# A change to a kernel

A Trainium2 kernel in raw Bass. Each change is traced through the code before it is run; then its result is given, and at the end why.

## The inputs

From the reference program:

~~~python
kernel_name = 'mk_macaron_d1_jaxref_r4_e17090'
_drawn_inputs = setup_inputs
def setup_inputs(seed: int=0):
    np.random.seed(seed)
    _w = jnp.asarray
    def _L0_attn_setup():
        import jax, jax.numpy as jnp
        import numpy as np
        H = 16
        def _alibi_slopes(n):
            start = 2.0 ** (-2.0 ** (-(np.log2(n) - 3)))
            return np.array([start * start ** i for i in range(n)], dtype=np.float32)
        key = jax.random.key(seed)
        ks = jax.random.split(key, 6)
        B, L, C = (2, 512, 256)
        scale = 0.02
        return {'q': jax.random.normal(ks[0], (B, L, C), dtype=jnp.float32), 'Wq': jax.random.normal(ks[1], (C, C), dtype=jnp.float32) * scale, 'Wk': jax.random.normal(ks[2], (C, C), dtype=jnp.float32) * scale, 'Wv': jax.random.normal(ks[3], (C, C), dtype=jnp.float32) * scale, 'Wo': jax.random.normal(ks[4], (C, C), dtype=jnp.float32) * scale, 'bo': jax.random.normal(ks[5], (C,), dtype=jnp.float32) * scale}
    _L0_attn_in = _L0_attn_setup()
    def _L0_ffn_setup():
        import jax, jax.numpy as jnp
        import numpy as np
        DIM = 256
        HIDDEN = 768
        SCALE = 1.0 / 127.0
        def _dequant(w_int, dtype):
            return w_int.astype(dtype) * jnp.asarray(SCALE, dtype)
        key = jax.random.key(seed)
        k_x, k_g, k_u, k_d = jax.random.split(key, 4)
        x = jax.random.normal(k_x, (4, 512, DIM), dtype=jnp.float32)
        w_gate = jax.random.randint(k_g, (HIDDEN, DIM), -127, 128, dtype=jnp.int32)
        w_up = jax.random.randint(k_u, (HIDDEN, DIM), -127, 128, dtype=jnp.int32)
        w_down = jax.random.randint(k_d, (DIM, HIDDEN), -127, 128, dtype=jnp.int32)
        return {'x': x, 'w_gate': w_gate, 'w_up': w_up, 'w_down': w_down}
    _L0_ffn_in = _L0_ffn_setup()
    _d = {'L0_attn_q': _L0_attn_in['q'], 'L0_attn_Wq': _L0_attn_in['Wq'], 'L0_attn_Wk': _L0_attn_in['Wk'], 'L0_attn_Wv': _L0_attn_in['Wv'], 'L0_attn_Wo': _L0_attn_in['Wo'], 'L0_attn_bo': _L0_attn_in['bo'], 'L0_ffn_w_gate': _L0_ffn_in['w_gate'], 'L0_ffn_w_up': _L0_ffn_in['w_up'], 'L0_ffn_w_down': _L0_ffn_in['w_down']}
    _x0 = _d['L0_attn_q']
    _d['L0_attn_q'] = jax.random.normal(jax.random.fold_in(jax.random.key(seed), 1), (8, 512, 256), dtype=_x0.dtype)
    del _x0
    return _d
def setup_inputs(seed=0):
    import zlib
    import numpy as np
    out = dict(_drawn_inputs(seed))
    spreads = {}
    factors = {'L0_attn_Wq': 35.652,
     'L0_attn_Wk': 35.332,
     'L0_attn_Wv': 34.73,
     'L0_attn_Wo': 34.803,
     'L0_attn_bo': 64.0}
    for name, (base, spread) in spreads.items():
        noise = np.random.default_rng([zlib.crc32(name.encode()), seed]).standard_normal(out[name].shape)
        drawn = base * np.exp(spread * noise) if base else spread * noise
        out[name] = jnp.asarray(drawn.astype(out[name].dtype))
    for name, factor in factors.items():
        out[name] = (out[name] * factor).astype(out[name].dtype)
    return out
~~~

## The kernel

This version passes the check below. Parts that the changes do not touch are left out, as marked.

~~~python
from contextlib import ExitStack
import numpy as np
import concourse.bass as bass
from concourse import mybir
F32 = mybir.dt.float32
F32R = mybir.dt.float32r
I32 = mybir.dt.int32
ALU = mybir.AluOpType
ACT = mybir.ActivationFunctionType
P = 128
B, L, C = 8, 512, 256
H, D = 16, 16
FF = 768
TT = L // P
KC = C // P
FT = FF // P
QH = 4
NQ = H // QH
STEPS = 2 * TT
SEG = 64
NSEG = L // SEG
ROW_BIAS = 4 * D
ROW_MAX = ROW_BIAS + 4 * NSEG
ROWS = ROW_MAX + 2
# ... lines 25 to 31 left out
def slopes():
    start = 2.0 ** (-2.0 ** (-(np.log2(H) - 3)))
    return np.array([start * start ** i for i in range(H)], dtype=np.float32)
def hi_lo(a):
    a = np.asarray(a, np.float32)
    u = a.view(np.uint32)
    hi = ((u + 0x7FF + ((u >> 12) & 1)) & np.uint32(0xFFFFF000)).view(np.float32)
    return hi, a - hi
def tables():
    s = slopes()
    pos = np.arange(L, dtype=np.float64)
    centre = SEG * np.arange(NSEG) + (SEG - 1) / 2
    inside = (np.arange(L)[None, :] // SEG) == np.arange(NSEG)[:, None]
    one = inside.astype(np.float32)
    off = np.where(inside, pos[None, :] - centre[:, None], 0.0).astype(np.float32)
    qb = np.zeros((4 * NSEG, H, L), np.float32)
    for h in range(H):
        a_hi, a_lo = hi_lo(one * s[h])
# ... lines 50 to 53 left out
    kb = np.concatenate([dist, dist, sign, sign, np.ones((2, L), np.float32)])
    j, i = np.arange(P)[:, None], np.arange(P)[None, :]
    t = SEG * (i // SEG) + (SEG - 1) / 2
    over = (i // SEG == j // SEG) & ((i > t) == (j > t)) & (np.abs(i - t) > np.abs(j - t))
    excess = np.where(over, 2.0 * np.abs(i - j), 0.0)
# ... lines 59 to 88 stand in the diff
MAX_LEAD = 28
def spread_tiles():
    weights = []
    for n in range(NQ):
        for s in range(STEPS):
            half = WEIGHTS[FILLS[n, s].split("_")[0][:-1]] / 2 if (n, s) in FILLS else 0
            weights.append((WEIGHT_SCORES, half, half, WEIGHT_VALUES if s % 2 else 0))
    whole, done, made, out = sum(map(sum, weights)), 0.0, 0, []
    for step in weights:
        counts = []
        for w in step:
            done += w
            until = int(MAX_TILES * done / whole + 1e-6)
            counts.append(until - made)
            made = until
        out.append(counts)
# ... lines 105 to 124 stand in the diff
        def sem(name):
            return ctx.enter_context(nc.semaphore(name))
        cursor = [-(-nc.sbuf_base // 32) * 32]
        def sb(name, shape, dt=F32, at=None):
            size = 4 * int(np.prod(shape[1:]))
            offset = cursor[0] if at is None else at
            if at is None:
                cursor[0] += -(-size // 32) * 32
            assert offset + size <= nc.sbuf_usable_end
            return nc.alloc_sbuf_tensor_at(name, shape, dt, offset=offset)
        def here():
            return cursor[0]
        x_sb = sb("x_sb", [P, B * TT * C])
        wgu_r = sb("wgu_r", [P, KC, 2 * FF], F32R, at=here())
        wgu = sb("wgu", [P, KC, 2 * FF])
        wdn_r = sb("wdn_r", [P, FT, C], F32R, at=here())
        wdn = sb("wdn", [P, FT, C])
        wqkv = sb("wqkv", [P, 2, KC, 3 * C], F32R)
        wo = sb("wo", [P, 2, KC, C], F32R)
        bo = sb("bo", [P, C])
        eye = sb("eye", [P, P])
        diag = sb("diag", [P, H, P])
        q_aug = sb("q_aug", [P, H, L], F32R)
        wgu_i = sb("wgu_i", [P, KC, 2 * FF], I32, at=here())
        wdn_i = sb("wdn_i", [P, FT, C], I32, at=here() + 4 * KC * 2 * FF)
        k_aug = sb("k_aug", [P, H, L], F32R)
        v_aug = sb("v_aug", [P, TT, H, 2 * D])
        xn = sb("xn", [P, TT, C])
        xnt = sb("xnt", [P, 2, KC, L], F32R)
        row_max = sb("row_max", [P, 2, TT, QH])
        max_in = sb("max_in", [P, TT, 2 * QH])
        den = sb("den", [P, TT, QH, 1])
        stats = sb("stats", [P, TT, 6])
        mean_var = sb("mean_var", [P, TT, 2])
        var = sb("var", [P, TT])
        rstd = sb("rstd", [P, TT])
# ... lines 161 to 166 stand in the diff
        hid_r = sb("hid_r", [P, 2, FT, L], F32R)
        gated = sb("gated", [P, 2, L])
        w_att = sb("w_att", [P, KC, 4 * C])
        cursor[0] = own
        probs = sb("probs", [P, 2, QH, L])
        parts = sb("parts", [P, 2, 2, 2, L], F32R)
        v_new = sb("v_new", [P, TT, C])
        heads_t = sb("heads_t", [P, L])
# ... lines 175 to 180 stand in the diff
        misc_tiles = misc.rearrange("p (t c) -> p t c", t=2)
        x_in = [sem(f"x_loaded{b}") for b in range(B)]
        gu_in, dn_in, eye_in, watt_in, att_in, aug_in, stored = (
            sem(n) for n in ("gu_in", "dn_in", "eye_in", "watt_in", "att_in", "aug_in", "stored"))
        w_ready, w_seen, w_reduced, beyond_ready = (sem(n) for n in ("w_ready", "w_seen", "w_reduced", "beyond_ready"))
        watt_hi, watt_ready, w_general = sem("watt_hi"), sem("watt_ready"), sem("w_general")
        ln_step, xn_ready = sem("ln_step"), sem("xn_ready")
# ... lines 188 to 194 stand in the diff
        parts_out = sem("parts_out")
        max_moved = sem("max_moved")
        st_done, exp_done, fixed = sem("st_done"), sem("exp_done"), sem("fixed")
        pv_done, heads_t_ready, den_ready, v_ready = (sem(n) for n in ("pv_done", "heads_t_ready", "den_ready", "v_ready"))
        block = ctx.enter_context(nc.Block())
        def wait(eng, s, value):
            if not (isinstance(value, int) and value <= 0):
                eng.wait_ge(s, value)
        def turns(eng, body):
            body(0)
            with eng.Fori(1, B - 1) as b:
                body(b)
            body(B - 1)
        def first(b):
            return isinstance(b, int) and b == 0
        def last(b):
            return isinstance(b, int) and b == B - 1
        def fills_of(b):
            return FIRST_FILLS if first(b) else LAST_FILLS if last(b) else ALL_FILLS
        def x_of(b, tile, n=1):
            at = b * (TT * C) + tile * C
            return x_sb[:, bass.ds(at, n * C)]
        def fill_parts(b, name):
            base = name.split("_")[0]
            seq = b + 1 if name.endswith("_next") else b - 1 if name.endswith("_prev") else b
            return seq, base[:-1], int(base[-1])
        @block.sync
        def _(sp):
            sp.dma_start(x_sb[:, 0:TT * C], d_x[0]).then_inc(x_in[0], 16)
            sp.dma_start(wgu_i[:], d_wgu.rearrange("(k p) n -> p k n", p=P)).then_inc(gu_in, 16)
            sp.dma_start(eye[:], d_eye).then_inc(eye_in, 16)
            sp.dma_start(wdn_i[:], d_wdn.rearrange("(k p) n -> p k n", p=P)).then_inc(dn_in, 16)
            for b in range(1, B):
                sp.dma_start(x_sb[:, b * TT * C:(b + 1) * TT * C], d_x[b]).then_inc(x_in[b], 16)
                if b == 1:
                    sp.dma_start(w_att[:], d_watt.rearrange("(k p) n -> p k n", p=P)).then_inc(watt_in, 16)
            sp.dma_start(bo[:], d_bo.to_broadcast([P, C])).then_inc(att_in, 16)
            sp.dma_start(diag[:], d_diag).then_inc(att_in, 16)
            def put_parts(half):
                sp.dma_start(d_parts[half], parts[:, half, :, :, :].rearrange("p a b t -> p (a b t)").bitcast(F32)
                             ).then_inc(parts_out, 16)
            def get_rows(quad, count):
                sp.wait_ge(parts_out, 16 * count)
                half = quad // 2
                these = slice(QH * (quad % 2), QH * (quad % 2 + 1))
                for rep in range(2):
                    for part in range(2):
                        for is_k, aug, r in ((0, q_aug, (2 * rep + part) * D), (1, k_aug, (2 * part + rep) * D)):
                            src = d_parts[half].rearrange("(h d) (a b t) -> d h a b t", d=D, a=2, b=2)
                            sp.dma_start(aug[r:r + D, quad * QH:(quad + 1) * QH, :].bitcast(F32),
                                         src[:, these, is_k, part, :]).then_inc(aug_done[quad], 16)
            def move_max(quad, made):
                sp.wait_ge(drained, made + 1)
                for part in range(2):
# ... lines 249 to 255 stand in the diff
            move_max(0, fill_no(-1, "max0_next"))
            def turn(b):
                for n in range(NQ):
                    if n + 1 < NQ:
                        move_max(n + 1, fill_no(b, f"max{n + 1}"))
                    elif not last(b):
# ... lines 262 to 268 stand in the diff
            turns(sp, turn)
            def store(b):
                sp.wait_ge(ffn[1]["y_used"], 2 * b + 2)
                sp.dma_start(d_out[b], x_of(b, 0, TT)).then_inc(stored, 16)
            for b in range(B):
                store(b)
            sp.wait_ge(stored, 16 * B)
        @block.gpsimd
        def _(pool):
            pool.wait_ge(w_seen, 3)
# ... lines 279 to 290 stand in the diff
                    pool.wait_ge(s["hid_hi"], FT * b + f + 1)
                    nc.gpsimd.tensor_tensor(hid_r[:, 1, f, :], hid[:, f % 2, :], hid_r[:, 0, f, :].bitcast(F32),
                                            ALU.subtract).then_inc(s["hid_lo"], 1)
            turns(pool, lambda b: split_hidden(0, b))
            def place_v(b, quad):
                nc.gpsimd.tensor_copy(
# ... lines 297 to 302 stand in the diff
            pool.wait_ge(att_in, 16 * 2)
            def add_bo(b):
                pool.wait_ge(xn_ready, TT * (B + b) + TT)
                for tile in range(TT):
                    nc.gpsimd.tensor_tensor(x_of(b, tile), x_of(b, tile), bo[:], ALU.add).then_inc(bo_added, 1)
            add_bo(0)
            def turn(b):
                for n in range(NQ):
                    for s in range(STEPS):
                        kt, pair = s // 2, s % 2
                        g = b * (NQ * STEPS) + n * STEPS + s
                        if (n, s) == (0, 3) and not first(b):
                            pool.wait_ge(pv_done, b * (NQ * TT))
                        if (n, s) == (3, 0) and not last(b):
                            pool.wait_ge(pv_done, b * (NQ * TT) + 2 * TT)
                            pool.wait_ge(drained, fill_no(b, "v1_next") + 1)
                        if (n, s) == (3, 4) and not last(b):
                            pool.wait_ge(pv_done, b * (NQ * TT) + 3 * TT)
                        pool.wait_ge(exp_done, g + 1)
                        tile = probs[:, kt % 2, 2 * pair:2 * pair + 2, kt * P:(kt + 1) * P]
                        nc.gpsimd.tensor_tensor(tile, tile, diag[:, n * QH + 2 * pair:n * QH + 2 * pair + 2, :],
                                                ALU.mult).then_inc(fixed, 1)
                        if (n, s) == (0, 3):
                            place_v(b, 3)
                        if not last(b):
                            if (n, s) == (1, 0):
                                add_bo(b + 1)
                            if (n, s) == (3, 0):
                                place_v(b + 1, 0)
# ... lines 332 to 338 stand in the diff
            def ffn_turn(w, b):
                s = ffn[w]
                def hidden_hi(f):
                    act.wait_ge(s["hid_ready"], FT * b + f + 1)
                    if f == 0:
                        wait(act, s["y_done"], 2 * b)
                    nc.scalar.copy(hid_r[:, 0, f, :], hid[:, f % 2, :]).then_inc(s["hid_hi"], 1)
                for f in range(FT):
                    act.wait_ge(s["gate_done"], FT * b + f + 1)
                    wait(act, s["hid_ready"], FT * b + f - 1)
                    nc.scalar.activation(gated[:, f % 2, :], ps[:, gate_at + f % 2, :], ACT.Silu, scale=DEQ
# ... lines 350 to 355 left out
            def turned(w, b):
                s = ffn[w]
                for k in range(KC):
                    act.wait_ge(s["turned"], 2 * b + k + 1 - 2 * w)
                    nc.scalar.copy(xnt[:, 0, k, :], ps[:, turn_at + k, :]).then_inc(s["xnt_hi"], 1)
            act.wait_ge(dn_in, 16)
            nc.scalar.copy(wdn_r[:], wdn_i[:]).then_inc(w_ready, 1)
            turned(0, 0)
            act.wait_ge(watt_in, 16)
            nc.scalar.copy(wqkv[:, 0, :, :], w_att[:, :, 0:3 * C]).then_inc(watt_hi, 1)
            nc.scalar.copy(wo[:, 0, :, :], w_att[:, :, 3 * C:4 * C]).then_inc(watt_hi, 1)
            turns(act, lambda b: ffn_turn(0, b))
# ... lines 368 to 384 stand in the diff
                    nc.scalar.copy(v_new[:, 2 * part:2 * part + 2, :], misc_tiles).then_inc(drained, 1)
                elif kind == "max":
# ... lines 387 to 394 stand in the diff
                act.wait_ge(pv_done, (quad_no + 1) * TT)
                nc.scalar.copy(heads_t[:, :], pv).then_inc(heads_t_ready, 1)
            def turn(b):
                for n in range(NQ):
                    for s in range(STEPS):
                        kt, pair = s // 2, s % 2
                        quad_no = b * NQ + n
# ... lines 402 to 404 left out
                        at = scores_at + 2 * pair
                        nc.scalar.activation(probs[:, kt % 2, 2 * pair:2 * pair + 2, :], ps[:, at:at + 2, :],
# ... lines 407 to 409 left out
                        name = FILLS.get((n, s))
                        if name in fills_of(b):
                            drain(b, name)
            turns(act, turn)
            take_heads(B * NQ - 1)
            for name in TAIL_FILLS:
                drain(B, name)
            turns(act, lambda b: ffn_turn(1, b))
        @block.vector
        def _(dve):
            def ln_stats(no, b, tile):
                nc.vector.bn_stats(stats[:, tile, :], x_of(b, tile)).then_inc(ln_step, 1)
# ... lines 422 to 424 left out
            def ln_links(no, which):
                for link in which:
                    dve.wait_ge(ln_step, no * LN_OPS + 2 * TT + link)
                    if link == 0:
                        ins = nc.vector.tensor_scalar(var[:, :], mean_var[:, :, 1], EPS, None, ALU.add)
                    elif link == 1:
                        ins = nc.vector.tensor_scalar(rstd[:, :].bitcast(I32), var[:, :].bitcast(I32), 1, None,
                                                      ALU.logical_shift_right)
                    elif link == 2:
                        ins = nc.vector.tensor_scalar(rstd[:, :].bitcast(I32), rstd[:, :].bitcast(I32), -1.0, MAGIC,
                                                      ALU.mult, ALU.add)
                    elif link % 3 == 0:
                        ins = nc.vector.scalar_tensor_tensor(newton[:, :], rstd[:, :], -0.5, rstd[:, :],
                                                             ALU.mult, ALU.mult)
                    elif link % 3 == 1:
                        ins = nc.vector.tensor_tensor(newton[:, :], newton[:, :], var[:, :], ALU.mult)
                    else:
                        ins = nc.vector.scalar_tensor_tensor(rstd[:, :], newton[:, :], 1.5, rstd[:, :],
                                                             ALU.add, ALU.mult)
                    ins.then_inc(ln_step, 1)
            def ln_apply(no, b, tiles):
                for tile in tiles:
                    dve.wait_ge(ln_step, (no + 1) * LN_OPS)
                    nc.vector.tensor_scalar(xn[:, tile, :], x_of(b, tile), mean_var[:, tile, 0:1],
                                            rstd[:, tile:tile + 1], ALU.subtract, ALU.mult).then_inc(xn_ready, 1)
# ... lines 450 to 455 left out
            def turned(w, b):
                s = ffn[w]
                for k in range(KC):
                    dve.wait_ge(s["xnt_hi"], 2 * b + k + 1 - 2 * w)
                    nc.vector.tensor_tensor(xnt[:, 1, k, :], ps[:, turn_at + k, :], xnt[:, 0, k, :].bitcast(F32),
                                            ALU.subtract).then_inc(s["xnt_ready"], 1)
            def ffn_turn(w, b):
                s = ffn[w]
                then = (2 * w * B + b + 1, b + 1) if not last(b) else (B, 0) if w == 0 else None
                for f in range(FT):
# ... lines 466 to 471 left out
                    nc.vector.scalar_tensor_tensor(hid[:, f % 2, :], ps[:, up_at + f % 2, :], DEQ, gated[:, f % 2, :],
                                                   ALU.mult, ALU.mult).then_inc(s["hid_ready"], 1)
# ... lines 474 to 482 left out
                for j in range(2):
                    dve.wait_ge(s["y_done"], 2 * b + j + 1)
                    nc.vector.scalar_tensor_tensor(x_of(b, 2 * j, 2), ps[:, y_at + j, :], 0.5 * DEQ, x_of(b, 2 * j, 2),
                                                   ALU.mult, ALU.add).then_inc(s["y_used"], 1)
# ... lines 487 to 509 left out
            nc.vector.tensor_tensor(wqkv[:, 1, :, :], w_att[:, :, 0:3 * C], wqkv[:, 0, :, :].bitcast(F32),
                                    ALU.subtract).then_inc(watt_ready, 1)
            nc.vector.tensor_tensor(wo[:, 1, :, :], w_att[:, :, 3 * C:4 * C], wo[:, 0, :, :].bitcast(F32),
                                    ALU.subtract).then_inc(watt_ready, 1)
            for b in range(1, B):
                dve.wait_ge(x_in[b], 16)
            turns(dve, lambda b: ffn_turn(0, b))
            dve.wait_ge(ffn[0]["y_used"], 2 * B)
            def row_maxima(b, start, stop):
                for k in range(start, stop):
# ... lines 520 to 526 left out
                    if u == 2 * STEPS - 1:
                        negate(b * NQ + quad, quad % 2)
            def negate(quad_no, slot):
                dve.wait_ge(s1_used, (quad_no + 1) * (2 * STEPS))
                m = row_max[:, slot, :, :]
                nc.vector.tensor_scalar(max_in[:, :, 0:QH].bitcast(F32R), m, -1.0, None, ALU.mult).then_inc(neg_hi, 1)
# ... lines 533 to 568 stand in the diff
                made = 0
                for n in range(NQ):
# ... lines 571 to 577 stand in the diff
                            stats_ready(then[0])
                        count = sum(TILES_AT[local])
                        row_maxima(b, made, made + (count + 1) // 2)
                        if n == 0 and s < 2:
                            ln_stats(*then, 2 * s + 1)
                        if (n, s) == (0, 2):
                            ln_gather(*then)
                        elif n == 0 and 2 < s < 6:
                            ln_links(then[0], (4 * s - 12, 4 * s - 11))
                        row_maxima(b, made + (count + 1) // 2, made + count)
                        made += count
                        if n == 0 and 2 < s < 6:
                            ln_links(then[0], (4 * s - 10, 4 * s - 9))
# ... lines 591 to 602 stand in the diff
            def matmul(out, lhs, rhs, start, stop, **k):
                return nc.tensor.matmul(out, lhs, rhs, start=start, stop=stop, **k)
            def turn_x(w, b):
                s = ffn[w]
                pe.wait_ge(xn_ready, TT * (2 * w * B + b + 1))
# ... lines 608 to 633 left out
            def gate_up(weights, dtype, s, b):
                for f in range(FT):
                    wait(pe, s["hid_ready"], FT * b + f - 1)
                    for which, at, done in ((0, gate_at, "gate_done"), (1, up_at, "up_done")):
# ... lines 638 to 644 left out
                        ins.then_inc(s[done], 1)
            def down(weights, dtype, s, b):
                for f in range(FT):
                    for part in range(2):
                        pe.wait_ge(s["hid_lo" if part else "hid_hi"], FT * b + f + 1)
                        for t in range(TT):
                            out = ps[:, y_at + t // 2, (t % 2) * C:(t % 2 + 1) * C]
                            tokens = hid_r[:, part, f, t * P:(t + 1) * P]
                            ins = matmul(out, tokens if dtype == F32R else tokens.bitcast(F32), weights[:, f, :],
                                         f == 0 and part == 0 and t % 2 == 0, f == FT - 1 and part == 1,
                                         skip_group_check=True)
                            if f == FT - 1 and part == 1 and t % 2 == 1:
# ... lines 657 to 663 left out
            def split_products(out, lhs, lhs_at, rhs, rhs_at, halves=range(KC)):
                for k in halves:
# ... lines 666 to 669 left out
            def fill(b, name, halves=(0, 1)):
                at = fill_no(b, name)
                seq, kind, part = fill_parts(b, name)
                tiles = [t for half in halves for t in (2 * half, 2 * half + 1)]
                if halves[0] == 0:
                    wait(pe, drained, at)
                if kind == "xt":
                    if halves[0] == 0:
                        pe.wait_ge(xn_ready, TT * (B + seq + 1))
# ... lines 679 to 684 stand in the diff
                    for t in halves:
                        tok = (2 * part + t) * P
                        ins = split_products(misc_tiles[:, t, :], xnt, slice(tok, tok + P), wqkv, slice(2 * C, 3 * C))
                elif kind == "max":
                    if halves[0] == 0:
                        pe.wait_ge(neg_ready, seq * NQ + part + 1)
                    for t in tiles:
                        ins = nc.tensor.transpose(misc[0:2 * QH, t * P:(t + 1) * P], max_in[:, t, :], eye[:])
                elif kind == "heads":
                    if halves[0] == 0:
                        pe.wait_ge(heads_t_ready, seq * NQ + part + 1)
# ... lines 696 to 704 stand in the diff
                if halves[-1] == 1:
                    ins.then_inc(filled, 1)
            def scores_for_max(b, start, stop):
                for k in range(start, stop):
                    tile = k + MAX_LEAD
                    if last(b) and tile >= MAX_TILES:
                        return
                    quad, u = (tile // (2 * STEPS)) % NQ, tile % (2 * STEPS)
                    seq = b + tile // MAX_TILES
                    h, t = quad * QH + u // TT, u % TT
                    if u == 0:
                        pe.wait_ge(aug_done[quad], (seq + 1) * (16 * 8))
                    wait(pe, s1_used, b * MAX_TILES + tile - 1)
                    matmul(ps[:, max_at + u % 2, :], q_aug[0:ROW_MAX, h, t * P:(t + 1) * P], k_aug[0:ROW_MAX, h, :],
                           True, True).then_inc(s1_done, 1)
            def weigh_values(quad_no, quad, kt, seq):
                pe.wait_ge(fixed, quad_no * STEPS + 2 * kt + 2)
                if kt == 0:
                    pe.wait_ge(v_ready, seq * NQ + quad + 1)
                    wait(pe, heads_t_ready, quad_no)
                for g in range(QH):
                    ins = matmul(pv[32 * g:32 * g + 32, :], v_aug[:, kt, quad * QH + g, :], probs[:, kt % 2, g, :],
                                 kt == 0, kt == TT - 1, skip_group_check=True)
                ins.then_inc(pv_done, 1)
# ... lines 729 to 735 stand in the diff
            scores_for_max(0, -MAX_LEAD, 0)
            fill(-1, FILLS_BEFORE[-1])
            def turn(b):
                made = 0
                for n in range(NQ):
                    for s in range(STEPS):
                        kt, pair = s // 2, s % 2
                        quad_no = b * NQ + n
# ... lines 744 to 747 left out
                        for i in range(2):
                            h = n * QH + 2 * pair + i
                            ins = matmul(ps[:, scores_at + 2 * pair + i, :], k_aug[0:ROWS, h, kt * P:(kt + 1) * P],
                                         q_aug[0:ROWS, h, :], True, True)
                        ins.then_inc(st_done, 1)
                        name = FILLS.get((n, s))
                        for piece, count in enumerate(TILES_AT[n * STEPS + s]):
                            if piece in (1, 2) and name in fills_of(b):
                                fill(b, name, (piece - 1,))
                            elif piece == 3 and s == 1 and not (first(b) and n == 0):
                                weigh_values(quad_no - 1, (n - 1) % NQ, TT - 1, b)
                            elif piece == 3 and s in (3, 5, 7):
# ... lines 760 to 762 left out
            turns(pe, turn)
            weigh_values(B * NQ - 1, NQ - 1, TT - 1, B - 1)
            for name in TAIL_FILLS:
                fill(B, name)
            pe.wait_ge(drained, fill_no(B, TAIL_FILLS[-1]) + 1)
            turns(pe, lambda b: ffn_turn(1, b))
def kernel(**inputs):
    import concourse.bacc as bacc
# ... lines 771 to 774 left out
    arrays = {
        "x_in": laid(x.reshape(B, TT, P, C).transpose(0, 2, 1, 3)).reshape(B, P, TT * C),
        "w_gate_up": laid(np.concatenate([np.asarray(inputs["L0_ffn_w_gate"]).T,
                                          np.asarray(inputs["L0_ffn_w_up"]).T], axis=1)),
        "w_down": laid(np.asarray(inputs["L0_ffn_w_down"]).T),
        "w_att": laid(np.concatenate([np.asarray(inputs[f"L0_attn_W{n}"]).T for n in "qkvo"], axis=1)),
# ... lines 781 to 787 stand in the diff
    out = run_bass_kernel_spmd(nc, [arrays], core_ids=[0]).results[0]["x_out"]
    return laid(out.reshape(B, P, TT, C).transpose(0, 2, 1, 3)).reshape(B, L, C)
~~~

## The check

Each version is built for the chip and then run in the instruction-level simulator with its race detector on. The run must end, and the outputs must be finite and agree with the reference within bounds. A version can fail by a data race, a semaphore race, a deadlock, NaN or inf, wrong values, a read of memory that it has not written, or a refusal by the build. The simulator fills memory that was never written with NaN and refuses most reads of bytes that still belong to an earlier tile.

## Change 1, to the kernel above

~~~diff
--- before.py
+++ after.py
@@ -59,30 +59,18 @@
     diag = np.exp(-s.astype(np.float64)[None, :, None] * excess[:, None, :]).astype(np.float32)
     return {"q_bias": qb, "k_bias": kb, "diag_table": diag, "eye_table": np.eye(P, dtype=np.float32)}
 FILLS = {
-    (0, 3): "heads3_prev", (0, 4): "turn1_prev", (0, 5): "max1", (0, 6): "xt0_next", (0, 7): "xt1_next",
-    (1, 0): "qk0_next", (1, 1): "qk1_next", (1, 3): "heads0", (1, 4): "qk2_next", (1, 5): "max2",
-    (1, 6): "qk3_next",
-    (2, 0): "out0_prev", (2, 1): "v0_next", (2, 3): "heads1", (2, 5): "max3", (2, 6): "v1_next",
-    (3, 0): "out1_prev", (3, 2): "turn0", (3, 3): "heads2", (3, 5): "max0_next",
+    (0, 3): "heads3_prev", (0, 4): "max1", (0, 5): "xt0_next", (0, 6): "xt1_next", (0, 7): "turn1_prev",
+    (1, 0): "qk0_next", (1, 1): "qk1_next", (1, 3): "heads0", (1, 4): "max2", (1, 5): "qk2_next",
+    (1, 7): "qk3_next",
+    (2, 0): "v0_next", (2, 1): "out0_prev", (2, 3): "heads1", (2, 4): "v1_next", (2, 5): "max3",
+    (2, 6): "out1_prev",
+    (3, 1): "turn0", (3, 3): "heads2", (3, 5): "max0_next",
 }
 ALL_FILLS = list(FILLS.values())
 FILLS_BEFORE = ["qk0_next", "qk1_next", "qk2_next", "qk3_next", "v0_next", "v1_next", "max0_next"]
 FIRST_FILLS = [f for f in ALL_FILLS if not f.endswith("_prev")]
 LAST_FILLS = [f for f in ALL_FILLS if not f.endswith("_next") or f.startswith("xt")]
 TAIL_FILLS = ["heads3_prev", "turn1_prev", "out0_prev", "out1_prev"]
-def fill_no(b, name):
-    if isinstance(b, int):
-        if b < 0:
-            return FILLS_BEFORE.index(name)
-        if b == 0:
-            return len(FILLS_BEFORE) + FIRST_FILLS.index(name)
-        if b >= B - 1:
-            until = len(FILLS_BEFORE) + len(FIRST_FILLS) + (B - 2) * len(ALL_FILLS)
-            if b == B - 1:
-                return until + LAST_FILLS.index(name)
-            return until + len(LAST_FILLS) + TAIL_FILLS.index(name)
-    return b * len(ALL_FILLS) + (
-        len(FILLS_BEFORE) + len(FIRST_FILLS) - len(ALL_FILLS) + ALL_FILLS.index(name))
 WEIGHT_SCORES, WEIGHT_VALUES = 2, 4.4
 WEIGHTS = {"heads": 2, "max": 2, "turn": 2, "xt": 2, "qk": 6, "v": 6, "out": 6}
 MAX_TILES = 2 * NQ * STEPS
@@ -105,20 +93,45 @@
     assert made == MAX_TILES
     return out
 TILES_AT = spread_tiles()
-HI_KINDS = ("xt", "qk", "turn")
-def hi_no(b, name):
+SPLIT, HEADS, OUT = ("xt", "qk", "turn"), ("heads",), ("out",)
+STAGED = SPLIT + HEADS + OUT
+def count_before(b, name, kinds):
     def of(fills):
-        return [f for f in fills if f.startswith(HI_KINDS)]
-    before, firsts, mids, lasts, tails = map(of, (FILLS_BEFORE, FIRST_FILLS, ALL_FILLS, LAST_FILLS, TAIL_FILLS))
+        return len([f for f in fills if f.startswith(kinds)])
+    def at(fills):
+        return of(fills[:fills.index(name)])
     if isinstance(b, int):
         if b < 0:
-            return before.index(name)
+            return at(FILLS_BEFORE)
         if b == 0:
-            return len(before) + firsts.index(name)
+            return of(FILLS_BEFORE) + at(FIRST_FILLS)
         if b >= B - 1:
-            until = len(before) + len(firsts) + (B - 2) * len(mids)
-            return until + (lasts.index(name) if b == B - 1 else len(lasts) + tails.index(name))
-    return b * len(mids) + (len(before) + len(firsts) - len(mids) + mids.index(name))
+            until = of(FILLS_BEFORE) + of(FIRST_FILLS) + (B - 2) * of(ALL_FILLS)
+            return until + (at(LAST_FILLS) if b == B - 1 else of(LAST_FILLS) + at(TAIL_FILLS))
+    return b * of(ALL_FILLS) + (of(FILLS_BEFORE) + of(FIRST_FILLS) - of(ALL_FILLS) + at(ALL_FILLS))
+def fill_no(b, name):
+    return count_before(b, name, ("",))
+def slot_of(b, name):
+    assert len([f for f in ALL_FILLS if f.startswith(STAGED)]) % 2 == 0
+    return count_before(b if isinstance(b, int) else 1, name, STAGED) % 2
+def two_before(b, name):
+    def of(fills):
+        return [f for f in fills if f.startswith(STAGED)]
+    if isinstance(b, int) and b < 0:
+        fills, earlier = of(FILLS_BEFORE), []
+    elif isinstance(b, int) and b == 0:
+        fills, earlier = of(FIRST_FILLS), of(FILLS_BEFORE)
+    elif isinstance(b, int) and b == B - 1:
+        fills, earlier = of(LAST_FILLS), of(ALL_FILLS)
+    elif isinstance(b, int) and b >= B:
+        fills, earlier = TAIL_FILLS, of(LAST_FILLS)
+    else:
+        fills, earlier = of(ALL_FILLS), of(ALL_FILLS)
+        assert of(FIRST_FILLS)[-2:] == earlier[-2:]
+    i = fills.index(name)
+    if i >= 2:
+        return b, fills[i - 2]
+    return (b - 1, earlier[i - 2]) if earlier else None
 def build_program(nc, d_x, d_wgu, d_wdn, d_watt, d_bo, d_qb, d_kb, d_diag, d_eye, d_out):
     d_parts = nc.dram_tensor("parts_scratch", (2, P, 2 * 2 * L), F32).ap()
     with ExitStack() as ctx:
@@ -161,6 +174,7 @@
         newton = sb("newton", [P, TT])
         w_max = sb("w_max", [P, 3])
         w_top = sb("w_top", [P, 1])
+        one = sb("one", [P, 1])
         beyond = sb("beyond", [P, 1], I32)
         own = here()
         hid = sb("hid", [P, 2, L])
@@ -175,6 +189,7 @@
         heads = sb("heads", [P, TT, C])
         att_t = sb("att_t", [P, 2, KC, L], F32R)
         max_row = sb("max_row", [2 * QH, L], F32R)
+        stage = sb("stage", [P, 2, L])
         ps = ctx.enter_context(nc.psum_tensor("ps", [P, 8, L], F32))
         scores_at, max_at, pv, misc = 0, 4, ps[:, 6, :], ps[:, 7, :]
         gate_at, up_at, turn_at, y_at = 0, 2, 4, 6
@@ -188,7 +203,12 @@
         ffn = [{n: sem(f"{n}_{w}") for n in ("turned", "xnt_ready", "gate_done", "up_done", "gated_ready",
                                              "hid_ready", "hid_hi", "hid_lo", "xnt_hi", "y_done", "y_used")} for w in ("a", "c")]
         ones_set, bo_added = sem("ones_set"), sem("bo_added")
-        filled, drained, hi_ready = sem("filled"), sem("drained"), sem("hi_ready")
+        filled, drained = sem("filled"), sem("drained")
+        split_hi = sem("split_hi")
+        done = {kinds: sem(f"{kinds[0]}_done") for kinds in (SPLIT, HEADS, OUT)}
+        def wait_done(eng, b, name):
+            kinds = next(k for k in done if name.startswith(k))
+            eng.wait_ge(done[kinds], count_before(b, name, kinds) + 1)
         s1_done, s1_used = sem("s1_done"), sem("s1_used")
         neg_hi, neg_ready = sem("neg_hi"), sem("neg_ready")
         aug_done = [sem(f"aug_done{n}") for n in range(NQ)]
@@ -249,7 +269,7 @@
                     sp.dma_start(q_aug[ROW_MAX + part:ROW_MAX + part + 1, quad * QH:(quad + 1) * QH, :].bitcast(F32),
                                  max_row[part * QH:(part + 1) * QH, :].bitcast(F32)).then_inc(max_moved, 16)
             for half in range(2):
-                sp.wait_ge(drained, fill_no(-1, f"qk{2 * half + 1}_next") + 1)
+                wait_done(sp, -1, f"qk{2 * half + 1}_next")
                 put_parts(half)
                 for quad in (2 * half, 2 * half + 1):
                     get_rows(quad, half + 1)
@@ -262,7 +282,7 @@
                         move_max(0, fill_no(b, "max0_next"))
                     if not last(b):
                         if n < 2:
-                            sp.wait_ge(drained, fill_no(b, f"qk{2 * n + 1}_next") + 1)
+                            wait_done(sp, b, f"qk{2 * n + 1}_next")
                             put_parts(n)
                         sp.wait_ge(st_done, b * (NQ * STEPS) + (n + 1) * STEPS)
                         get_rows(n, 2 * b + (3 if n == 0 else 4))
@@ -279,12 +299,14 @@
             nc.gpsimd.partition_all_reduce(w_top[:, :], w_max[:, 2:3], P, bass.bass_isa.ReduceOp.max).then_inc(w_reduced, 1)
             pool.wait_ge(w_ready, 2)
             pool.wait_ge(watt_ready, 1)
-            pool.dma_start(q_aug[ROW_BIAS:ROW_MAX, :, :], d_qb).then_inc(aug_in, 16)
-            pool.dma_start(k_aug[ROW_BIAS:ROWS, :, :],
-                           d_kb.rearrange("r (o t) -> r o t", o=1).to_broadcast([ROWS - ROW_BIAS, H, L])
-                           ).then_inc(aug_in, 16)
+            for h in range(0, H, H // 2):
+                pool.dma_start(q_aug[ROW_BIAS:ROW_MAX, h:h + H // 2, :], d_qb[:, h:h + H // 2, :]).then_inc(aug_in, 16)
+                pool.dma_start(k_aug[ROW_BIAS:ROWS, h:h + H // 2, :],
+                               d_kb.rearrange("r (o t) -> r o t", o=1).to_broadcast([ROWS - ROW_BIAS, H // 2, L])
+                               ).then_inc(aug_in, 16)
             nc.gpsimd.memset(v_aug[:], 1.0).then_inc(ones_set, 1)
-            pool.wait_ge(ones_set, 1)
+            nc.gpsimd.memset(one[:], 1.0).then_inc(ones_set, 1)
+            pool.wait_ge(ones_set, 2)
             def split_hidden(w, b):
                 s = ffn[w]
                 for f in range(FT):
@@ -297,6 +319,33 @@
                     v_aug[:, :, quad * QH:(quad + 1) * QH, 0:D],
                     v_new[:, :, quad * QH * D:(quad + 1) * QH * D].rearrange("p t (g d) -> p t g d", g=QH),
                 ).then_inc(v_ready, 1)
+            def split(b, name):
+                seq, kind, part = fill_parts(b, name)
+                taken = stage[:, slot_of(b, name), :]
+                if kind == "qk":
+                    hi, lo = (parts[:, part // 2, part % 2, i, :] for i in range(2))
+                    if not (isinstance(seq, int) and seq == 0):
+                        pool.wait_ge(parts_out, 16 * 2 * seq)
+                else:
+                    to = xnt if kind == "xt" else att_t
+                    hi, lo = to[:, 0, part, :], to[:, 1, part, :]
+                pool.wait_ge(drained, fill_no(b, name) + 1)
+                nc.gpsimd.tensor_tensor(hi, taken, one[:, :].to_broadcast([P, L]), ALU.mult).then_inc(split_hi, 1)
+                pool.wait_ge(split_hi, count_before(b, name, SPLIT) + 1)
+                nc.gpsimd.tensor_tensor(lo, taken, hi.bitcast(F32), ALU.subtract).then_inc(done[SPLIT], 1)
+            def add_out(b, name):
+                seq, kind, part = fill_parts(b, name)
+                pool.wait_ge(bo_added, TT * (seq + 1))
+                pool.wait_ge(drained, fill_no(b, name) + 1)
+                xs = x_of(seq, 2 * part, 2)
+                nc.gpsimd.tensor_tensor(xs, stage[:, slot_of(b, name), :], xs, ALU.add).then_inc(done[OUT], 1)
+            def take(b, name):
+                if name.startswith(SPLIT):
+                    split(b, name)
+                elif name.startswith("out"):
+                    add_out(b, name)
+            for name in FILLS_BEFORE:
+                take(-1, name)
             pool.wait_ge(drained, fill_no(-1, "v1_next") + 1)
             for quad in range(3):
                 place_v(0, quad)
@@ -332,7 +381,12 @@
                                 place_v(b + 1, 1)
                             if (n, s) == (3, 4):
                                 place_v(b + 1, 2)
+                        name = FILLS.get((n, s))
+                        if name in fills_of(b):
+                            take(b, name)
             turns(pool, turn)
+            for name in TAIL_FILLS:
+                take(B, name)
             turns(pool, lambda b: split_hidden(1, b))
         @block.scalar
         def _(act):
@@ -368,17 +422,14 @@
             def drain(b, name):
                 at = fill_no(b, name)
                 seq, kind, part = fill_parts(b, name)
-                if kind in ("heads", "out"):
-                    return
                 act.wait_ge(filled, at + 1)
-                if kind == "xt":
-                    nc.scalar.copy(xnt[:, 0, part, :], misc).then_inc(hi_ready, 1)
-                elif kind == "qk":
-                    half, is_k = part // 2, part % 2
-                    if not (isinstance(seq, int) and seq == 0):
-                        act.wait_ge(parts_out, 16 * 2 * seq)
-                    nc.scalar.activation(parts[:, half, is_k, 0, :], misc, ACT.Copy,
-                                         scale=1.0 if is_k else D ** -0.5).then_inc(hi_ready, 1)
+                if kind in STAGED:
+                    before = two_before(b, name)
+                    if before:
+                        wait_done(act, *before)
+                    nc.scalar.activation(stage[:, slot_of(b, name), :], misc, ACT.Copy,
+                                         scale=D ** -0.5 if kind == "qk" and part % 2 == 0 else 1.0
+                                         ).then_inc(drained, 1)
                 elif kind == "v":
                     if not (isinstance(seq, int) and seq == 0):
                         act.wait_ge(v_ready, NQ * seq)
@@ -387,8 +438,6 @@
                     quad_no = seq * NQ + part
                     wait(act, max_moved, quad_no * (16 * 2))
                     nc.scalar.copy(max_row[:, :], misc[0:2 * QH, :]).then_inc(drained, 1)
-                elif kind == "turn":
-                    nc.scalar.copy(att_t[:, 0, part, :], misc).then_inc(hi_ready, 1)
             for name in FILLS_BEFORE:
                 drain(-1, name)
             def take_heads(quad_no):
@@ -533,36 +582,16 @@
                 dve.wait_ge(neg_hi, quad_no + 1)
                 nc.vector.scalar_tensor_tensor(max_in[:, :, QH:2 * QH], m, -1.0, max_in[:, :, 0:QH],
                                                ALU.mult, ALU.subtract).then_inc(neg_ready, 1)
-            def drain(b, name):
-                at = fill_no(b, name)
+            def divide(b, name):
                 seq, kind, part = fill_parts(b, name)
-                if kind in HI_KINDS:
-                    dve.wait_ge(hi_ready, hi_no(b, name) + 1)
-                if kind in ("xt", "turn"):
-                    to = xnt if kind == "xt" else att_t
-                    nc.vector.tensor_tensor(to[:, 1, part, :], misc, to[:, 0, part, :].bitcast(F32),
-                                            ALU.subtract).then_inc(drained, 1)
-                elif kind == "qk":
-                    half, is_k = part // 2, part % 2
-                    nc.vector.scalar_tensor_tensor(parts[:, half, is_k, 1, :], misc, 1.0 if is_k else D ** -0.5,
-                                                   parts[:, half, is_k, 0, :].bitcast(F32),
-                                                   ALU.mult, ALU.subtract).then_inc(drained, 1)
-                elif kind == "heads":
-                    dve.wait_ge(filled, at + 1)
-                    got = misc.rearrange("p (t g d) -> p t g d", t=TT, g=QH)
-                    nc.vector.reciprocal(den[:, :, :, :], got[:, :, :, D:D + 1]).then_inc(den_ready, 1)
-                    dve.wait_ge(den_ready, seq * NQ + part + 1)
-                    nc.vector.tensor_tensor(
-                        heads[:, :, part * QH * D:(part + 1) * QH * D].rearrange("p t (g d) -> p t g d", g=QH),
-                        got[:, :, :, 0:D], den[:, :, :, :].to_broadcast([P, TT, QH, D]), ALU.mult
-                    ).then_inc(drained, 1)
-                elif kind == "out":
-                    dve.wait_ge(filled, at + 1)
-                    dve.wait_ge(bo_added, TT * (seq + 1))
-                    xs = x_of(seq, 2 * part, 2)
-                    nc.vector.tensor_tensor(xs, misc, xs, ALU.add).then_inc(drained, 1)
-            for name in FILLS_BEFORE[:-1]:
-                drain(-1, name)
+                got = stage[:, slot_of(b, name), :].rearrange("p (t g d) -> p t g d", t=TT, g=QH)
+                dve.wait_ge(drained, fill_no(b, name) + 1)
+                nc.vector.reciprocal(den[:, :, :, :], got[:, :, :, D:D + 1]).then_inc(den_ready, 1)
+                dve.wait_ge(den_ready, seq * NQ + part + 1)
+                nc.vector.tensor_tensor(
+                    heads[:, :, part * QH * D:(part + 1) * QH * D].rearrange("p t (g d) -> p t g d", g=QH),
+                    got[:, :, :, 0:D], den[:, :, :, :].to_broadcast([P, TT, QH, D]), ALU.mult
+                ).then_inc(done[HEADS], 1)
             row_maxima(0, -MAX_LEAD, 0)
             def turn(b):
                 then = (2 * B, 0) if last(b) else (B + b + 1, b + 1)
@@ -571,7 +600,7 @@
                     for s in range(STEPS):
                         local = n * STEPS + s
                         if (n, s) == (0, 0) and last(b):
-                            dve.wait_ge(drained, fill_no(1, "out1_prev") + 1)
+                            wait_done(dve, 1, "out1_prev")
                         if n == 0 and s < 2:
                             ln_stats(*then, 2 * s)
                         if (n, s) == (0, 2):
@@ -591,12 +620,11 @@
                         if (n, s) == (0, 5):
                             ln_apply(*then, range(TT))
                         name = FILLS.get((n, s))
-                        if name in fills_of(b):
-                            drain(b, name)
+                        if name in fills_of(b) and name.startswith(HEADS):
+                            divide(b, name)
             turns(dve, turn)
-            for name in TAIL_FILLS:
-                drain(B, name)
-            dve.wait_ge(drained, fill_no(B, TAIL_FILLS[-1]) + 1)
+            divide(B, TAIL_FILLS[0])
+            wait_done(dve, B, TAIL_FILLS[-1])
             turns(dve, lambda b: ffn_turn(1, b))
         @block.tensor
         def _(pe):
@@ -679,6 +707,8 @@
                     for t in tiles:
                         ins = nc.tensor.transpose(misc[:, t * P:(t + 1) * P], xn[:, t, part * P:(part + 1) * P], eye[:])
                 elif kind == "qk":
+                    if name == "qk0_next" and not (isinstance(b, int) and b < 0):
+                        wait_done(pe, b, "xt1_next")
                     w0 = (part % 2) * C + (part // 2) * P
                     ins = split_products(misc, wqkv, slice(w0, w0 + P), xnt, slice(0, L), halves)
                 elif kind == "v":
@@ -696,9 +726,13 @@
                     for t in tiles:
                         ins = nc.tensor.transpose(misc[:, t * P:(t + 1) * P], heads_t[:, t * P:(t + 1) * P], eye[:])
                 elif kind == "turn":
+                    if halves[0] == 0:
+                        wait_done(pe, b, "heads1" if part == 0 else "heads3_prev")
                     for t in tiles:
                         ins = nc.tensor.transpose(misc[:, t * P:(t + 1) * P], heads[:, t, part * P:(part + 1) * P], eye[:])
                 elif kind == "out":
+                    if name == "out0_prev":
+                        wait_done(pe, b, "turn1_prev")
                     for t in halves:
                         tok = (2 * part + t) * P
                         ins = split_products(misc_tiles[:, t, :], att_t, slice(tok, tok + P), wo, slice(0, C))
@@ -729,7 +763,7 @@
             pe.wait_ge(ffn[0]["xnt_ready"], 2 * (B + 1))
             pe.wait_ge(ffn[0]["hid_ready"], FT * B)
             pe.wait_ge(ffn[0]["y_used"], 2 * B)
-            pe.wait_ge(aug_in, 16 * 2)
+            pe.wait_ge(aug_in, 16 * 4)
             pe.wait_ge(watt_ready, 2)
             for name in FILLS_BEFORE[:-1]:
                 fill(-1, name)
@@ -781,7 +815,7 @@
         "b_out": laid(np.asarray(inputs["L0_attn_bo"]).reshape(1, C)),
         **tables(),
     }
-    nc = bacc.Bacc("TRN2", target_bir_lowering=False, num_devices=1, dynamic_dma_scratch_size=8192)
+    nc = bacc.Bacc("TRN2", target_bir_lowering=False, num_devices=1, dynamic_dma_scratch_size=4096)
     args = [nc.dram_tensor(n, a.shape, mybir.dt.from_np(a.dtype), kind="ExternalInput").ap() for n, a in arrays.items()]
     args.append(nc.dram_tensor("x_out", (B, P, TT * C), F32, kind="ExternalOutput").ap())
     build_program(nc, *args)
~~~

### Trace

1. The hunks in order.
   - `FILLS` is rescheduled: `xt0_next` moves from (0,6) to (0,5), `xt1_next` to (0,6), `turn1_prev` to (0,7). `max`, `qk`, `v`, `out` and `turn0` also move.
   - `fill_no`/`hi_no` become `count_before`; `slot_of` and `two_before` are new.
   - New buffers are `one` [P,1] and `stage` [P,2,L]. New semaphores are `split_hi` and the three in `done`.
   - SP waits on `done` for qk before `put_parts`.
   - Pool: bias DMAs are halved (`aug_in` reaches 64), `one` is set, and `split`/`add_out` are added.
   - ACT `drain` copies bank 7 (`misc`) into `stage`.
   - DVE keeps only `divide`.
   - PE gains waits on `done`, and the DMA scratch goes from 8192 to 4096.

2. Space. Up to `own`, in bytes:
   - x_sb 32768, wgu 12288, wdn 6144, wqkv 12288, wo 4096, bo 1024, eye 512, diag 8192, q_aug 32768, k_aug 32768, v_aug 8192, xn 4096, xnt 8192.
   - The small tensors through `beyond` add 672, which gives 164000.
   - The attention overlay is 16384+16384+4096+2048+4096+8192+2048+4096 = 57344, for a total of 221344.
   - 229376−4096 = 225280, so 3936 are left before the unseen base. The old figures left 3968, only 32 bytes more. No refusal is shown.

3. Slots. The staged names in `ALL_FILLS` are heads3_prev, xt0, xt1, turn1_prev, qk0, qk1, heads0, qk2, qk3, out0_prev, heads1, out1_prev, turn0, heads2: 14, even.
   - `FILLS_BEFORE` has 4 staged and `FIRST_FILLS` 10, so the middle offset is 4+10−14 = 0 and the slot parity holds in the `Fori`.
   - For turn 1, `two_before` gives `(b - 1, "turn0")`. In SPLIT the formula yields 0·8+(4+7−8)+7 = 10, and the integer count at b=0 is 4+6 = 10. Agreed.
   - The last turn has 10 staged, so the four tail fills wait on turn0, heads2 and then each other.

4. Can `parts` be overwritten under its DMA? `split` waits `parts_out` for `16 * 2 * seq`. At seq=1 that is 32, both initial `put_parts`. Those are issued from `wait_done(sp, -1, ...)`, which Pool's `take(-1, name)` loop feeds. Closed.

5. Who now guards reads of the split data?
   - For `qk0_next`, PE waits until `xt1_next` is done. For `turn` it waits on heads1 or heads3_prev. For `out0_prev` it waits on turn1_prev.
   - PE's turn1_prev wait in the last turn also covers the `xnt` that the second FFN reads first, because Pool's split increments follow in its order, each behind a `split_hi` wait.
   - x(0) in the last turn: `wait_done(dve, 1, "out1_prev")` gives 1·2−2+1+1 = 2, which are both adds for sequence 0. Closed.

6. Operands. In `split` and `add_out` Pool touches only `stage`, `one`, `parts`, `xnt`, `att_t` and x, all in SBUF, so the Trainium skill's PSUM page rule that GpSimd cannot touch PSUM is kept. `one` is set before use by `wait_ge(ones_set, 2)`.

7. `den`: does `reciprocal` overwrite it under the previous multiply? In middle turns the `ln_step` waits separate the two. In the tail, heads2's multiply and heads3_prev's reciprocal have only DVE queue order between them. The skill does not say how such a write after a read is judged, so a small doubt stays.

8. The moved `xt0_next` needs its producer checked. PE's fill says, for xt with `halves[0] == 0`, `pe.wait_ge(xn_ready, TT * (B + seq + 1))`. In turn b=0, seq=1, so the value is 4·10 = 40. The DVE LN with number `B + b + 1` = 9 supplies exactly that, in `ln_apply(*then, range(TT))` at `(n, s) == (0, 5)`, raising `xn_ready` from 36 to 40. Does DVE reach it independently of PE's step 5?

9. DVE's order at (0,5): `row_maxima(b, made, made + (count + 1) // 2)`, links 8 and 9, `row_maxima(... made + count)`, links 10 and 11, then `ln_apply`. All of the step's score tiles must therefore be reduced first.

10. The step's tile count. Total weight is 32·2 + 72 (fills) + 16·4.4 = 206.4, for 64 tiles.
   - Before step 5: scores 10, values at s=1,3 8.8, heads3_prev 2, max1 2: 22.8, giving int(7.07) = 7 tiles.
   - Step 5 adds (2, 1, 1, 4.4). The cumulative sums 24.8, 25.8, 26.8, 31.2 give 7, 8, 8, 9.
   - `TILES_AT[5]` is [0,1,0,1], count 2. DVE needs relative tiles 7 and 8.

11. PE's order at (0,5): the two score matmuls, then the loop over pieces. At piece 1 `name in fills_of(b)` holds (`xt0_next` is in `FIRST_FILLS`), so `fill(b, name, (0,))` runs and waits for `xn_ready` ≥ 40. The lines issuing the tiles of each piece (760–762) are left out. Whichever side of the fill call they stand on, piece 3's tile (relative 8) comes after the fills of pieces 1 and 2 in PE's stream.

12. Could another instruction unblock either side?
   - DVE's second `row_maxima` reads relative tile 8 from PSUM. Only `scores_for_max` on PE writes it, with `s1_done`. The reduction's own wait is in omitted lines, but the passing kernel hands these tiles over by `s1_done`.
   - `xn_ready` comes only from `ln_apply`, behind that reduction and behind links 10 and 11.
   - The cycle is PE at the xt0 fill → `xn_ready` 40 → `ln_apply` → relative tile 8 → PE after the xt0 fill.
   - In the old table the fill was at (0,6), after all step 5 tiles, so the cycle did not exist.
   - Each engine meets its waits in program order, so nothing depends on timing.

13. The max fills, of which max1 and max2 moved: max1 at (0,4) needs relative tiles below 4, and over 5 exist. max2 at (1,4) needs 20, and about 23 exist. max3 needs 36 of about 45, and max0_next 52 of about 60. These have their producers ahead of them, in contrast to `xt0_next`.

14. Weighing. The stage protocol, counts and space hold up. The `den` reuse is only a possible complaint and lies at the tail. The cycle at (0,5) in turn 0 is certain on every schedule and comes much earlier. The forecast is a hang, with PE waiting on `xn_ready` and DVE on a score tile.

Verdict before the run: it deadlocks (chance of passing: 4 in 100).

### Result

The version deadlocked.

~~~text
DeadlockException: Deadlock detected!
simulate(): machine quiescent with 62 timeline(s) still parked — deadlock:
  core 0 I-1160: parked on SemWait { wait: SyncWait { sync_type: semaphore, id: 148, ant_name: Some("filled"), wait_mode: sem_ge_imm, wait_value: Some(9), wait_reg: None }, receive_overhead_ns: 4 }
  core 0 I-154: parked on SemWait { wait: SyncWait { sync_type: semaphore, id: 151, ant_name: Some("xt_done"), wait_mode: sem_ge_imm, wait_value: Some(8), wait_reg: None }, receive_overhead_ns: 0 }
  core 0 I-2456: parked on SemWait { wait: SyncWait { sync_type: semaphore, id: 154, ant_name: Some("s1_done"), wait_mode: sem_ge_imm, wait_value: Some(36), wait_reg: None }, receive_overhead_ns: 7 }
[cut]
~~~

## Trying a fix

Step 12 found this cycle. DVE's `s1_done` 36 is 28 + 8, relative tile 8; ACT's `filled` 9 is `xt0_next`, number 8; SP's `xt_done` 8 is `qk1_next`. Swapping in `turn1_prev` frees (0,5) without changing tile counts, since both fills weigh 2.

~~~diff
--- before.py
+++ after.py
@@ -60,5 +60,5 @@
     return {"q_bias": qb, "k_bias": kb, "diag_table": diag, "eye_table": np.eye(P, dtype=np.float32)}
 FILLS = {
-    (0, 3): "heads3_prev", (0, 4): "max1", (0, 5): "xt0_next", (0, 6): "xt1_next", (0, 7): "turn1_prev",
+    (0, 3): "heads3_prev", (0, 4): "max1", (0, 5): "turn1_prev", (0, 6): "xt0_next", (0, 7): "xt1_next",
     (1, 0): "qk0_next", (1, 1): "qk1_next", (1, 3): "heads0", (1, 4): "max2", (1, 5): "qk2_next",
     (1, 7): "qk3_next",
~~~

At (0,6) every step 5 tile precedes the xt0 fill, so `ln_apply` can raise `xn_ready`. `turn1_prev` needs only heads3_prev, divided at (0,3). The 14 staged names and their parity stay, and the tail's turn1_prev wait covers the last `xnt` splits. The risks are a fault hidden behind the hang, such as the tail reuse of `den`, and left-out waits. A pass is more likely than not. Chance of passing: 82 in 100.

The patched version failed with a data race.

~~~text
RaceCondition: Single-core race (core 0)
WRITE(den_68) without proper synchronization with prior op READ(den_68) which is DVE instruction #1135, but this WRITE is only synchronized with DVE instructions through #1134.
Prior Instruction I-3184 : DVE TensorTensor wait:S[den_ready]>=31 out=[dt.float32@heads_86_set+128:[[1024, 128], [256, 4], [1, 64]]] in=[dt.float32@stage_89_set+512:[[1024, 128], [32, 16], [1, 16]], dt.float32@den_68_set:[[16, 128], [1, 16], [0, 16]]] op=AluOpType.mult  update:S[heads_done]++1
Current Instruction I-3186 : DVE Reciprocal wait:S[drained]>=157 out=[dt.float32@den_68_set:[[16, 128], [1, 16]]] in=[dt.float32@stage_89_set+16:[[1024, 128], [32, 16]]]  update:S[den_ready]++1
~~~

### A second try, on top of the first

The cycle is gone and the den reuse doubted in step 7 now shows. Prior I-3184 waits `den_ready` 31 = 7·4 + 2 + 1, so it is heads2's multiply of sequence 7. Current I-3186 waits `drained` 157 = 7 + 16 + 6·20 + 13 + 1, the tail's heads3_prev, whose `reciprocal` rewrites `den`. Its synchronization reaches only DVE #1134, not the multiply #1135. The old multiply raised `drained`, which ordered later fills behind it; the change moved that increment to `done[HEADS]`, and ACT now drains heads3_prev after waiting only for turn0. A repair can make each reciprocal wait for the previous multiply. `divide` is the one place covering every call: seq·NQ + part multiplies precede it, and `wait` skips the zero of the first.

~~~diff
--- before.py
+++ after.py
@@ -587,4 +587,5 @@
                 got = stage[:, slot_of(b, name), :].rearrange("p (t g d) -> p t g d", t=TT, g=QH)
                 dve.wait_ge(drained, fill_no(b, name) + 1)
+                wait(dve, done[HEADS], seq * NQ + part)
                 nc.vector.reciprocal(den[:, :, :, :], got[:, :, :, D:D + 1]).then_inc(den_ready, 1)
                 dve.wait_ge(den_ready, seq * NQ + part + 1)
~~~

Each reciprocal now follows the completed multiply before it. The counts run 0 to 31 without a gap, and heads3_prev uses `b - 1`, giving 4b - 1 in the loop. The awaited increment comes from an earlier DVE instruction, so no cycle arises. No space or slot changes. The run had reached the tail, leaving mainly the second FFN, its overlay of `probs` and `parts`, and the final values as risks. Chance of passing: 88 in 100.

The patched version passed the check.

The passing run confirms both edits together: the cycle and the `den` race are gone; the patched version was not run on a chip. The patch cures both. It gives up two moves, `xt0_next` at (0,5) and `xt1_next` at (0,6). A single wait for heads2 before `divide(B, TAIL_FILLS[0])` would be another place (not run). The first cause's "relative tile 8" is relative tile 7. "Waiting only for turn0" omits ACT's `filled` wait.

## Why change 1 failed

Two rules decide the case. The first comes from the code: each engine here meets its waits in program order, so a fill may not wait for work that another engine places behind a tile issued after that fill. The old table held `xt0_next` at (0,6), after all step 5 tiles. A chip would hang too, since no other instruction raises either semaphore (not run); the Trainium skill's page "Debugging Trainium Hangs" lists unsatisfiable waits as a cause of hangs.

The second comes from the race message: a DVE write to `den` must be synchronized with the earlier DVE read of it, and queue order alone does not count. Before the change, PE's next fill waited for the `drained` that the multiply raised, and DVE's next reciprocal waited for that fill. After it, heads0, heads1 and heads2 stay in order through ACT's `two_before` waits, because the next heads fill, or a staged fill before it, waits for the earlier heads. From heads2 to the following heads3_prev there is no such wait: inside the turns the `ln_step` waits at `n == 0` order the two, and the tail has neither.

The trace in hindsight. The forecast was right, and steps 8 to 12 reached the real cycle; the recounted weights 206.4, 22.8 and [0,1,0,1] hold. Step 12's "→ relative tile 8 →" holds but is not where DVE stops: the first tile missing is relative tile 7, so DVE stops in its first `row_maxima`. Step 11 rested on left-out lines but argued both placements; 36 indicates that the fill precedes its piece's tile.

Step 7 is false in "In middle turns the `ln_step` waits separate the two" for the reciprocals of heads1 and heads2, since those waits stand only at `n == 0`. Its doubt about the tail was sound, and the run of the first try settled it: the check refuses that reuse of `den`. Step 14 was therefore too mild in "only a possible complaint"; the hang hid a second fault. The patched version passed with the wait added.

To carry over. When a schedule table moves a consumer earlier on one engine, list what its producer on the other engine must finish first, and check that none of it depends on work issued behind the moved consumer. When a semaphore increment moves to another instruction, list also the buffer reuses that the old increment kept in order, the tail included.
